# A change to a kernel

A Trainium2 kernel in raw Bass. Each change is traced through the code before it is run; then its result is given, and at the end why.

## The inputs

From the reference program:

~~~python
kernel_name = 'mk_conv_seq_d1_conv_nhwc768_1b4fcf'
_drawn_inputs = setup_inputs
def setup_inputs(seed: int = 0):
    np.random.seed(seed)
    _w = jnp.asarray
    def _rec_inputs():
        import jax
        import jax.numpy as jnp
        _gk = jax.random.key(seed)
        x = -4.65e-05 + 0.9999 * jax.random.normal(jax.random.fold_in(_gk, 1), (4, 128, 128, 768), jnp.float32)
        return x
    x = _rec_inputs()
    def _L0_conv_setup():
        import jax, jax.numpy as jnp
        import numpy as np
        HIDDEN = 768
        NUM_BLOCKS = 8
        BLOCK = HIDDEN // NUM_BLOCKS
        FACTOR = 1
        LAMBDA = 0.01
        SCALE = 0.02
        def _softshrink(v, lam):
            return jnp.sign(v) * jnp.maximum(jnp.abs(v) - lam, 0.0)
        key = jax.random.key(seed)
        k0, k1, k2, k3, k4 = jax.random.split(key, 5)
        B, H, W, C = (4, 128, 128, HIDDEN)
        x = jax.random.normal(k0, (B, H, W, C), dtype=jnp.float32)
        w1 = SCALE * jax.random.normal(k1, (2, NUM_BLOCKS, BLOCK, BLOCK * FACTOR), dtype=jnp.float32)
        b1 = SCALE * jax.random.normal(k2, (2, NUM_BLOCKS, BLOCK * FACTOR), dtype=jnp.float32)
        w2 = SCALE * jax.random.normal(k3, (2, NUM_BLOCKS, BLOCK * FACTOR, BLOCK), dtype=jnp.float32)
        b2 = SCALE * jax.random.normal(k4, (2, NUM_BLOCKS, BLOCK), dtype=jnp.float32)
        return {'x': x, 'w1': w1, 'b1': b1, 'w2': w2, 'b2': b2}
    _L0_conv_all = _L0_conv_setup()
    _L0_conv_in = {k: v for k, v in _L0_conv_all.items() if k in ('w1', 'b1', 'w2', 'b2', )}
    del _L0_conv_all
    return {
        "x": x,
        "L0_conv_w1": _L0_conv_in["w1"],
        "L0_conv_b1": _L0_conv_in["b1"],
        "L0_conv_w2": _L0_conv_in["w2"],
        "L0_conv_b2": _L0_conv_in["b2"],
    }
def setup_inputs(seed=0):
    import zlib
    import numpy as np
    out = dict(_drawn_inputs(seed))
    spreads = {}
    factors = {'L0_conv_b1': 8.0}
    for name, (base, spread) in spreads.items():
        noise = np.random.default_rng([zlib.crc32(name.encode()), seed]).standard_normal(out[name].shape)
        drawn = base * np.exp(spread * noise) if base else spread * noise
        out[name] = jnp.asarray(drawn.astype(out[name].dtype))
    for name, factor in factors.items():
        out[name] = (out[name] * factor).astype(out[name].dtype)
    return out
~~~

## The kernel

This version passes the check below. Parts that the changes do not touch are left out, as marked.

~~~python
from contextlib import ExitStack
import numpy as np
import concourse.bass as bass
from concourse import mybir
F32 = mybir.dt.float32
F32R = mybir.dt.float32r
ALU = mybir.AluOpType
ACT = mybir.ActivationFunctionType
IMAGES, SIZE, HIDDEN, BLOCKS = 4, 128, 768, 8
BLOCK = HIDDEN // BLOCKS
UNITS = IMAGES * BLOCKS
# ... lines 12 to 21 stand in the diff
THIRD = BLOCK // 3
SPREAD = SIZE // 4
A_ROWS = 4
NA = TILE_ROWS // A_ROWS
CHUNK = 4
NQ = BLOCK // CHUNK
# ... lines 28 to 30 left out
NF = NQ - LATE
F_SLOTS = [(0, HALF + 1), (HALF + 1, SIZE)]
PIECES = [(1, 11), (12, 23), (24, 35), (36, 47)]
NP = len(PIECES)
FOLD_ROWS = 6
NFOLD = 2 * NP
A_ORDER = [g for t in range(NP) for b in range(3) for g in ((t, b), (2 * NP - 1 - t, b))]
# ... lines 38 to 49 left out
def slot_rows():
    rows = [0] * SIZE
# ... lines 52 to 57 left out
def sum_rows(b):
    own = [image_row(j) for j in range(TILE_ROWS)]
    spread = [4 * i + 2 for i in range(SPREAD)]
    last = spread[SPREAD // 2:]
    if b == 0:
        last = last[-1:] + last[:-1]
    return spread[:SPREAD // 2] + own + last
A_ACT = [at for at in range(NA) if at % 2 == 0 or at == NA - 3]
A_DVE = [at for at in range(NA) if at not in A_ACT]
EARLY = 18
INNER = (48, 81)
SEGMENTS = [(0, 0, BLOCK, 0, 0), (0, BLOCK, SIZE, 1, 0), (1, 0, HALF, 1, SIZE - BLOCK), (1, HALF, SIZE, 0, 0),
            (2, 0, BLOCK - HALF, 0, HALF), (2, BLOCK - HALF, SIZE, 1, 0)]
W2_COLUMNS = [tile * 2 * BLOCK for tile, *_ in SEGMENTS]
# ... lines 72 to 77 left out
    even, odd = np.zeros((SIZE, SIZE)), np.zeros((SIZE, SIZE))
# ... lines 79 to 98 left out
def fourier_mlp(nc, x, w1, b1, w2, b2, dft, out):
    with ExitStack() as ctx:
        def sb(name, shape, dtype=F32):
            return ctx.enter_context(nc.sbuf_tensor(name, shape, dtype))
        def sem(name):
            return ctx.enter_context(nc.semaphore(name))
        xs = [sb(f"x{i}", [SIZE, TILE_ROWS, SIZE]) for i in range(2)]
        spectrum = sb("spectrum", [SIZE, SIZE * PITCH])
        U = spectrum[:, :].rearrange("p (s j) -> p s j", j=PITCH)
        whole = [sb(f"whole{i}", [SIZE, 2, SIZE, 2]) for i in range(2)]
        halved = [sb(f"halved{i}", [SIZE, SIZE, 2]) for i in range(2)]
        mixed = [sb(f"mixed{i}", [SIZE, 2, 2, 2 * BLOCK]) for i in range(2)]
        hidden = [sb(f"hidden{i}", [SIZE, 2, 2, SIZE]) for i in range(2)]
        middle = [sb(f"middle{i}", [SIZE, 2, SIZE]) for i in range(2)]
        excess = sb("excess", [SIZE, BLOCK, 8])
        real_kw = sb("real_kw", [SIZE, BLOCK, 6])
        sums_high, sums_low = (sb(f"sums_{x}", [SIZE, RING, SIZE, CHUNK], F32R) for x in ("high", "low"))
        doubled = sb("doubled", [SIZE, FOLD_ROWS, SIZE])
        mats = sb("mats", [SIZE, 7 * SIZE])
        iw_high, iw_low = (sb(f"iw_{x}", [SIZE, 2, SIZE], F32R) for x in ("high", "low"))
        w1_whole = [sb(f"w1_whole{i}", [SIZE, 2, BLOCK]) for i in range(2)]
        w1_halved = [sb(f"w1_halved{i}", [SIZE, 2, BLOCK]) for i in range(2)]
        w2t = [sb(f"w2t{i}", [SIZE, 6 * BLOCK]) for i in range(2)]
# ... lines 122 to 132 stand in the diff
            return psum[0:p, i, 0:n]
# ... lines 134 to 145 stand in the diff
        def bank_d(s):
            pair = psum[:, 4 + 2 * (s % 2):6 + 2 * (s % 2), :].rearrange("p y n -> p (y n)")
            return pair.rearrange("p (q n) -> p q n", q=8)[:, :, 0:BLOCK]
        def rows_d(s):
            return 8 if None not in GROUPS[s] else 6
        def parts_d(s):
            return bank_d(s).rearrange("p q c -> p c q")[:, :, 0:rows_d(s)]
        bank_flip = bank(0, SIZE, 2 * BLOCK).rearrange("p (k c) -> p k c", k=2)
        def bank_e(q):
            return bank(4 + q % E_BANKS).rearrange("p (c h) -> p h c", h=SIZE)
        def bank_f(q):
            return bank(F_BANKS[q % len(F_BANKS)] if q < NF else 2 + q - NF).rearrange("p (h c) -> p h c", c=CHUNK)
        def spread_sums(q):
            first = bank_f(q)[:, 0]
            return bass.AP(first.tensor, first.offset, [first.ap[0], [(SIZE - SPREAD // 2) * CHUNK, 2], [CHUNK, SPREAD // 2], [1, CHUNK]])
        def spread_part(t, q):
            b, c = divmod(q * CHUNK, THIRD)
            second = (MIDDLE, MIDDLE + 2, MIDDLE + 1)[b]
            first = t[:, b, BLOCK + c:BLOCK + c + CHUNK]
            return bass.AP(first.tensor, first.offset, [first.ap[0], [(second - b) * SIZE, 2], [3 * SIZE, SPREAD // 2], [1, CHUNK]])
        x_loaded = [[sem(f"x_loaded{i}_{p}") for p in range(NP)] for i in range(2)]
        half_set, x_halved = sem("half_set"), sem("x_halved")
# ... lines 168 to 174 stand in the diff
        padding_set = sem("padding_set")
        w_negated = sem("w_negated")
        middle_done = sem("middle_done")
        u_zeroed = sem("u_zeroed")
        early_gathered, first_halved = sem("early_gathered"), sem("first_halved")
        whole_gathered, halved_gathered = sem("whole_gathered"), sem("halved_gathered")
        a_done, act_copied, dve_copied = sem("a_done"), sem("act_copied"), sem("dve_copied")
# ... lines 182 to 188 stand in the diff
        pool_steps, dve_sums = sem("pool_steps"), sem("dve_sums")
        unfold_even, unfolded = sem("unfold_even"), sem("unfolded")
        block = ctx.enter_context(nc.Block())
        PAIRS = UNITS // 2
        UNROLL = 2
        PER_IMAGE = BLOCKS // 2
        def channels(m, par):
            return bass.ds((m % PER_IMAGE) * (2 * BLOCK) + par * BLOCK, BLOCK)
        def pixels(t, m, par):
            return t[m // PER_IMAGE].rearrange("h w c -> w h c")[:, :, channels(m, par)]
        def mirrored(t, lo, hi):
            return t[:, TILE_ROWS - hi:TILE_ROWS - lo + 1, :][:, ::-1, :]
        def transfers(t, view, p):
# ... lines 202 to 214 left out
            if p == 0:
                yield t[:, MIDDLE, 0:BLOCK], view[:, HALF]
                yield t[:, MIDDLE, BLOCK:], view[:, SIZE - 2, 0:THIRD]
        TRANSFERS = [14] + [12] * (NP - 1)
        def columns(s):
            return [k for k, kw in enumerate(GROUPS[s]) if kw is not None]
        def first_parts(lo, hi):
            j = 2 + 2 * GROUPS[0][0]
            return U[:, lo:hi, j:j + 8].rearrange("p s (y c r) -> p c y s r", y=2, c=2)
        def pairs(s):
            return 1 if GROUPS[s][1] is None else 2
        def evict_views(g):
            (t, b), (own, spread) = g, group_slots(*g)
            j = 2 if t < NP else 4
            third = U[b * THIRD:(b + 1) * THIRD, spread:spread + A_ROWS, j:j + SIZE]
# ... lines 230 to 258 stand in the diff
                    sp.dma_start(image, tile).then_inc(x_stored[par][p], 16)
            sp.dma_start(mats[:, :], dft[:, 0:7 * SIZE]).then_inc(mats_loaded, 16)
            sp.dma_start(excess[:, :, :].rearrange("p a b -> p (a b)")[:, 0:2 * SIZE],
# ... lines 262 to 271 stand in the diff
                        if p < NP:
                            store_piece(m, par, p)
                        if p > 0:
# ... lines 275 to 281 stand in the diff
            for par in range(2):
                for p in range(NP):
                    sp.wait_ge(x_stored[par][p], PAIRS * (16 * TRANSFERS[p]))
        @block.gpsimd
        def _(pool):
            def fold(m, par):
                t = xs[par]
                steps = (m * 2 + par - 1) * (2 * NFOLD)
                for i in range(NFOLD):
                    lo, hi = max(i * FOLD_ROWS, 1), i * FOLD_ROWS + (FOLD_ROWS - 1)
                    if i % 2 == 0:
                        pool.wait_ge(x_loaded[par][i // 2], (m + 1) * (16 * TRANSFERS[i // 2]))
                    up, down, twice = t[:, lo:hi + 1, :], mirrored(t, lo, hi), doubled[:, 0:hi + 1 - lo]
# ... lines 295 to 302 left out
                    pool.tensor_tensor(up, up, down, ALU.add).then_inc(pool_steps, 1)
                    pool.wait_ge(pool_steps, steps + 2 * (i + 1))
                    if i == 0:
                        pool.tensor_tensor(odd, t[:, 0, BLOCK:], twice_odd, ALU.subtract)
# ... lines 307 to 313 stand in the diff
            pool.wait_ge(half_set, 1)
            halve(0, 0)
            fold(0, 1)
            with pool.Fori(1, PAIRS) as m:
# ... lines 318 to 323 left out
        def _(act):
            def gather_whole(s):
                w, j = whole[s % 2], 2 + 2 * GROUPS[s][0]
                if s == REAL:
                    re, im = (U[:, :, j:j + 2].rearrange("p s k -> p k s") for j in (2, SIZE + 2))
                    act.activation(w[0:BLOCK, :, :, 0], re[0:BLOCK], ACT.Copy)
                    act.activation(w[BLOCK:SIZE, :, :, 0], im[HALF:BLOCK], ACT.Copy).then_inc(whole_gathered, 1)
                elif s == 0:
                    act.activation(w[0:BLOCK, :, slice(*INNER)], first_parts(*INNER)[0:BLOCK, 0], ACT.Copy).then_inc(whole_gathered, 1)
                elif GROUPS[s][3] is None:
# ... lines 334 to 336 left out
                    act.activation(w[BLOCK:SIZE, 1, :, 0], U[HALF:BLOCK, :, j + 5], ACT.Copy).then_inc(whole_gathered, 1)
                else:
                    parts = U[:, :, j:j + 8].rearrange("p s (y c r) -> p c y s r", y=2, c=2)
                    act.activation(w[0:BLOCK], parts[0:BLOCK, 0], ACT.Copy)
                    act.activation(w[BLOCK:SIZE], parts[HALF:BLOCK, 1], ACT.Copy).then_inc(whole_gathered, 1)
            def gather_halved(s):
                h, j = halved[s % 2], 2 + 2 * GROUPS[s][0]
                if s == REAL:
                    im = U[:, :, SIZE + 2:SIZE + 4].rearrange("p s k -> p k s")
                    act.activation(h[0:HALF, :, 0], im[0:HALF, 0], ACT.Copy)
                    act.activation(h[HALF:SIZE, :, 0], im[0:HALF, 1], ACT.Copy).then_inc(halved_gathered, 1)
                elif GROUPS[s][3] is None:
                    act.activation(h[0:HALF], U[0:HALF, :, j + 2:j + 4], ACT.Copy)
                    act.activation(h[HALF:SIZE, :, 0], U[0:HALF, :, j + 5], ACT.Copy).then_inc(halved_gathered, 1)
                else:
                    parts = U[:, :, j:j + 8].rearrange("p s (y c r) -> p c y s r", y=2, c=2)
                    act.activation(h[0:HALF], parts[0:HALF, 1, 0], ACT.Copy)
                    act.activation(h[HALF:SIZE], parts[0:HALF, 1, 1], ACT.Copy).then_inc(halved_gathered, 1)
            def hide(par, n, s):
                act.wait_ge(c_done, n * NS + (s + 1))
                tiles = hidden[s % 2]
                act.activation(tiles[:, 0, 0:pairs(s)], bank_c[:, 0, 0:pairs(s)], ACT.Relu,
                               bias=b1t[par][:, 0:1]).then_inc(relu_done, 1)
                k = pairs(s) if None not in GROUPS[s] else 1
                act.activation(tiles[:, 1, 0:k], bank_c[:, 1, 0:k], ACT.Relu,
                               bias=b1t[par][:, 2:3]).then_inc(relu_done, 1)
            def exceed(n, s):
                act.wait_ge(d_done, n * NS + (s + 1))
                if s >= 1:
                    act.wait_ge(shrunk, n * NS + s)
                act.activation(excess[:, :, 0:rows_d(s)], parts_d(s), ACT.Relu, bias=over[:, 0:1]).then_inc(excess_done, 1)
            def forward(n):
                for at in A_ACT:
                    act.wait_ge(a_done, n * NA + (at + 1))
                    src = bank_a(at).rearrange("p (s j) -> p s j", s=A_ROWS)
                    rows, third = evict_views(A_ORDER[at])
                    act.activation(rows, src[0:BLOCK], ACT.Copy)
                    act.activation(third, src[BLOCK:], ACT.Copy).then_inc(act_copied, 1)
            def negate(m, par, k):
                act.wait_ge(w_loaded[par], (m + 1) * W_LOADS * 16)
                parts = [w1_whole[par][BLOCK:SIZE, 0], w1_halved[par][:, 0]]
# ... lines 378 to 384 stand in the diff
                gather_whole(0)
                act.wait_ge(w_loaded[par], (m + 1) * W_LOADS * 16)
                gather_halved(1)
                gather_whole(1)
                for k in range(NS // 2 + 2):
                    odd, even = 2 * k + 1, 2 * k + 2
                    if k > 0 and odd < NS:
                        act.wait_ge(b_done, n * NS + (odd - 1))
                        gather_whole(odd)
                    if k > 0:
                        hide(par, n, even - 4)
                    if k > 1:
                        exceed(n, odd - 4)
                    if k > 0 and odd - 2 < NS:
# ... lines 399 to 406 stand in the diff
                    if k > 0:
                        exceed(n, even - 4)
                    if even < NS:
                        gather_halved(even)
# ... lines 411 to 451 stand in the diff
                    ends, odd = t[:, 0:MIDDLE + 1:MIDDLE, 0:BLOCK], t[:, MIDDLE, BLOCK:]
                    dve.tensor_tensor(ends, ends, ends, ALU.add)
                    dve.tensor_tensor(t[:, 0, BLOCK:], t[:, 0, BLOCK:], odd, ALU.add)
                dve.tensor_tensor(up, up, down, ALU.add).then_inc(dve_sums, 1)
# ... lines 456 to 459 left out
            dve.memset(U[0:BLOCK, HALF + 1:SIZE, 2:4], 0.0).then_inc(u_zeroed, 1)
            def unfold_step(n, par, k):
                x_unit, (lo, hi) = xs[par], PIECES[k // 2]
                up, down = x_unit[:, lo:hi + 1, :], mirrored(x_unit, lo, hi)
                if k == 0:
                    dve.wait_ge(f_added, n * NF + NF)
                    dve.wait_ge(f_late_added, n * LATE + LATE)
                even, odd = x_unit[:, 0, BLOCK:], x_unit[:, MIDDLE, BLOCK:]
                if k % 2 == 0:
                    if k == 0:
                        dve.tensor_tensor(even, even, odd, ALU.add)
                    dve.tensor_tensor(up, up, down, ALU.add).then_inc(unfold_even, 1)
                else:
                    dve.wait_ge(unfold_even, n * NP + (k // 2 + 1))
# ... lines 474 to 493 stand in the diff
                    if len(views) == 3:
                        dve.tensor_copy(views[0], src[0:BLOCK, 0:A_ROWS - 1])
                        dve.tensor_copy(views[1], src[0:BLOCK, A_ROWS - 1:])
                    else:
                        dve.tensor_copy(views[0], src[0:BLOCK])
                    dve.tensor_copy(views[-1], src[BLOCK:]).then_inc(dve_copied, 1)
                    if at in (EARLY - 1, EARLY + 1):
                        dve.wait_ge(act_copied, n * len(A_ACT) + EARLY // 2)
                        dve.wait_ge(dve_copied, n * len(A_DVE) + EARLY // 2)
                        lo, hi = (0, INNER[0]) if at < EARLY else (INNER[1], SIZE)
                        parts = first_parts(lo, hi)
                        dve.tensor_copy(whole[0][0:BLOCK, :, lo:hi], parts[0:BLOCK, 0])
# ... lines 506 to 511 stand in the diff
                dve.tensor_copy(whole[0][BLOCK:SIZE, :, slice(*INNER)], parts[HALF:BLOCK, 1]).then_inc(early_gathered, 1)
                dve.tensor_copy(halved[0][0:HALF, slice(*INNER)], parts[0:HALF, 1, 0])
# ... lines 514 to 520 stand in the diff
                                  ALU.add, ALU.max).then_inc(middle_done, 1)
            def shrink(n, s):
                rows, j = rows_d(s), 2 + 2 * GROUPS[s][0]
                dst = real_kw[:, :, :] if s == REAL else U[:, 0:BLOCK, j:j + rows]
                dve.wait_ge(excess_done, n * NS + (s + 1))
                dve.scalar_tensor_tensor(dst, parts_d(s), LAMBDA, excess[:, :, 0:rows], op0=ALU.add,
# ... lines 527 to 557 stand in the diff
                part = x_unit[:, :, q * CHUNK:(q + 1) * CHUNK]
                dve.scalar_tensor_tensor(part, part, 0.5, bank_f(q)[:, SPREAD // 2:SIZE - SPREAD // 2], op0=ALU.mult, op1=ALU.add)
                part = spread_part(x_unit, q)
                if q == 0:
                    dve.wait_ge(x_halved, n + 1)
                dve.tensor_tensor(part, part, spread_sums(q), ALU.add).then_inc(f_added if q < NF else f_late_added, 1)
            def inverse(par, n):
                for batch in range(0, NQ, BATCH):
                    for q in range(batch, batch + BATCH):
                        dve.wait_ge(high_copied, n * NQ + (q + 1))
                        dve.tensor_tensor(sums_low[:, q % RING], bank_e(q), sums_high[:, q % RING],
                                          ALU.subtract).then_inc(low_copied, 1)
                    for q in range(batch - BATCH, batch):
                        if q >= 0:
                            add(par, n, q)
            def forward_next(n, m, par):
                forward(n)
                for q in range(NF, NQ):
                    add(1 - par, n - 1, q)
            def body(loop, unit, last=False):
                m, par = loop * UNROLL + (unit + 1) // 2, (unit + 1) % 2
                n = m * 2 + par
# ... lines 580 to 588 stand in the diff
                    body(loop, unit)
            for unit in range(2 * UNROLL - 1):
                body(PAIRS // UNROLL - 1, unit, last=unit == 2 * UNROLL - 2)
            inverse(1, UNITS - 1)
            for q in range(NF, NQ):
                add(1, UNITS - 1, q)
            for k in range(2 * NP):
                unfold_step(UNITS - 1, 1, k)
        @block.tensor
        def _(pe):
            def mat(columns):
                return mats[:, columns]
            def stage_a(m, par, n, first, end, end_of=None):
                for at, g in list(enumerate(A_ORDER))[first:end]:
                    if at % (NA // NP) == 0:
                        pe.wait_ge(x_folded[par], m * NFOLD + 2 * (at // (NA // NP) + 1))
                    if at >= AHEAD + 4:
                        if at % 2 == 0:
# ... lines 607 to 619 stand in the diff
                    last.then_inc(a_done, 1)
            def wait_banks_b(n, s):
                if s == 0:
                    pe.wait_ge(f_added, n * NF)
                elif s >= 2:
                    pe.wait_ge(b_copied, n * NS + (s if s > 2 else 1))
            def stage_b_whole(par, n, s):
                if s == 0:
                    pe.wait_ge(w_negated, (n + 1) * W_SIGNS)
# ... lines 629 to 632 left out
                for k in columns(s):
                    last = pe.matmul(bank_b(s, k), whole[s % 2][:, k // 2, :, k % 2], w1_whole[par][:, :, :].rearrange("p r o -> p (r o)"),
                                     start=s % 2 == 0 and k % 2 == 0, stop=s % 2 == 1, skip_group_check=True)
                if s % 2 == 1:
                    last.then_inc(b_done, 1)
            def stage_b_halved(par, n, s):
                if s % 2 == 1:
                    wait_banks_b(n, s)
                if s == 0:
                    pe.wait_ge(first_halved, n + 1)
                else:
                    pe.wait_ge(halved_gathered, n * (NS - 1) + s)
                for i in range(2):
                    for y in range(2):
                        if i + 2 * y in columns(s):
                            rows = slice(y * HALF, (y + 1) * HALF)
                            last = pe.matmul(bank_b(s, i + 2 * y), halved[s % 2][rows, :, i],
                                             w1_halved[par][rows, :, :].rearrange("p r o -> p (r o)"),
                                             start=s % 2 == 1 and i == 0, stop=s % 2 == 0, skip_group_check=True)
                if s % 2 == 0:
                    last.then_inc(b_done, 1)
            def stage_c(n, s):
                pe.wait_ge(b_copied, n * NS + (s + 1))
# ... lines 656 to 660 left out
                for i in range(pairs(s)):
                    flat = mixed[s % 2][:, i].rearrange("p y o -> p (y o)")
                    out = [bank_c[:, 0, i], middle_c[:, i], bank_c[:, 1, i]]
                    for tile in range(3 if i + 2 in columns(s) else 2):
                        last = pe.matmul(out[tile], flat[:, tile * SIZE:(tile + 1) * SIZE], mat(FH), start=True, stop=True)
                last.then_inc(c_done, 1)
            def sums_d(s, k):
                return bank_d(s)[:, 2 * k:2 * k + 2]
# ... lines 669 to 682 stand in the diff
                    if k == 2:
                        pe.wait_ge(relu_done, n * (2 * NS) + (2 * s + 2))
                    last = pe.matmul(sums_d(s, k), hidden[s % 2][:, k // 2, k % 2], w2_tile(par, slice(0, SIZE), 2 * (k // 2)),
                                     start=False, stop=s % 2 == 1, skip_group_check=True)
                if s % 2 == 1:
                    last.then_inc(d_done, 1)
            def stage_d_middle(par, n, s):
                pe.wait_ge(middle_done, n * NS + (s + 1))
                for i in range(2):
                    for y in range(2):
                        if i + 2 * y in columns(s):
                            rows = slice(y * HALF, (y + 1) * HALF)
                            last = pe.matmul(sums_d(s, i + 2 * y), middle[s % 2][rows, i], w2_tile(par, rows, 1),
                                             start=False, stop=s % 2 == 0, skip_group_check=True)
                if s % 2 == 0:
                    last.then_inc(d_done, 1)
            def flip(n):
                pe.wait_ge(b_copied, n * NS + NS)
                pe.wait_ge(shrunk, n * NS + (REAL + 1))
                pe.matmul(bank_flip, mat(FLIP_RE), real_kw[:, :, 0::4].rearrange("p c k -> p k c"), start=True, stop=False)
                pe.matmul(bank_flip, mat(FLIP_IM), real_kw[:, :, 1::4].rearrange("p c k -> p k c"), start=False, stop=True).then_inc(flip_done, 1)
            def stage_e(n, q):
                if q == 0:
                    pe.wait_ge(shrunk, n * NS + NS)
                    pe.wait_ge(flip_copied, n + 1)
                if q >= E_BANKS:
                    pe.wait_ge(low_copied, n * NQ + (q - E_BANKS + 1))
                for i in range(CHUNK):
                    last = pe.matmul(bank_e(q)[:, :, i], U[:, q * CHUNK + i, 4:], mat(IH_FIRST if q * CHUNK < THIRD else IH), start=True, stop=True)
                last.then_inc(e_done, 1)
            def stage_f(n, q):
                pe.wait_ge(low_copied, n * NQ + (q + 1))
                if len(F_BANKS) <= q < NF:
                    pe.wait_ge(f_added, n * NF + (q - len(F_BANKS) + 1))
                for j, (lo, hi) in enumerate(F_SLOTS):
# ... lines 718 to 720 left out
                    last = pe.matmul(out, iw_low[:, j], high, start=False, stop=True)
                last.then_inc(f_done, 1)
            def layers(par, n):
                for k in range(NS // 2 + 2):
                    odd, even = 2 * k - 1, 2 * k
                    if 0 < odd < NS:
                        stage_b_whole(par, n, odd)
                    if k > 0:
                        stage_c(n, even - 2)
                    if k > 1:
                        stage_d_outer(par, n, odd - 2)
                    if 0 < odd < NS:
                        stage_c(n, odd)
                    if k > 0:
                        if even >= NS:
# ... lines 736 to 743 stand in the diff
                        stage_b_halved(par, n, even)
# ... lines 745 to 752 stand in the diff
            def inverse(n):
                for batch in range(0, NQ, BATCH):
                    for q in range(batch, batch + BATCH):
                        stage_e(n, q)
                    for q in range(batch - BATCH, batch):
                        if q >= 0:
                            stage_f(n, q)
            def late(n):
                for q in range(NF, NQ):
                    stage_f(n, q)
            def body(loop, unit):
                m, par = loop * UNROLL + unit // 2, unit % 2
                n = m * 2 + par
                layers(par, n)
                stage_a(m + par, 1 - par, n + 1, 0, AHEAD)
                inverse(n)
                stage_a(m + par, 1 - par, n + 1, AHEAD, NA, end_of=n)
# ... lines 770 to 776 stand in the diff
                    body(loop, unit)
            for unit in range(2 * UNROLL - 1):
                body(PAIRS // UNROLL - 1, unit)
            layers(1, UNITS - 1)
            inverse(UNITS - 1)
# ... lines 782 to 794 left out
~~~

## The check

Each version is built for the chip and then run in the instruction-level simulator with its race detector on. The run must end, and the outputs must be finite and agree with the reference within bounds. A version can fail by a data race, a semaphore race, a deadlock, NaN or inf, wrong values, a read of memory that it has not written, or a refusal by the build. The simulator fills memory that was never written with NaN and refuses most reads of bytes that still belong to an earlier tile.

## Change 1, to the kernel above

~~~diff
--- before.py
+++ after.py
@@ -12,10 +12,10 @@
 HALF = SIZE // 2
 LAMBDA = 0.01
 FW_EVEN, FW_ODD, FH, IH, IH_FIRST, FLIP_RE, FLIP_IM, IW_COS, IW_SIN = (slice(SIZE * i, SIZE * (i + 1)) for i in range(9))
-GROUPS = [(1, 2, 3, 4), (0, None, HALF, None)] + [tuple(range(k, k + 4)) for k in range(5, HALF - 3, 4)]
+GROUPS = [(1, 2, 3, 4), (5, 6, 7, 8), (0, None, HALF, None)] + [tuple(range(k, k + 4)) for k in range(9, HALF - 3, 4)]
 GROUPS += [(HALF - 3, HALF - 2, HALF - 1, None)]
 NS = len(GROUPS)
-REAL = 1
+REAL = 2
 PITCH = SIZE + 4
 TILE_ROWS = 3 * SIZE // 4
 MIDDLE = TILE_ROWS // 2
@@ -122,11 +122,6 @@
         over = sb("over", [SIZE, 1])
         half = sb("half", [SIZE, 1])
         b1t = [sb(f"b1t{i}", [SIZE, 3]) for i in range(2)]
-        LOW_ROW = 32
-        b2t = [sb(f"b2t{i}", [LOW_ROW + 1, 2 * BLOCK]) for i in range(2)]
-        b2_high = sb("b2_high", [LOW_ROW + 1, 2 * BLOCK], F32R)
-        b2_parts = sb("b2_parts", [SIZE, 2 * BLOCK], F32R)
-        picks = sb("picks", [SIZE, SIZE], F32R)
         b2_rows = [sb(f"b2_rows{i}", [SIZE, 2, BLOCK]) for i in range(2)]
         psum = ctx.enter_context(nc.psum_tensor("psum", [SIZE, 8, 512], F32))
         def bank(i, p=SIZE, n=512):
@@ -134,12 +129,17 @@
         E_BANKS, F_BANKS = 3, [0, 1, 7]
         AHEAD = 2
         def bank_a(at):
-            return bank(2 + at if at < AHEAD else 4 + (at + 1) % 4)
+            return bank(2 + at if at < AHEAD else (4, 7, 5, 6)[(at - AHEAD) % 4])
         def banks_b(s):
             return 6 if s == 1 else 0
         def bank_b(s, k):
+            if s == 1:
+                return bank_d(s)[:, 2 * k:2 * k + 2]
             return bank(banks_b(s) + k // 2)[:, (k % 2) * 2 * BLOCK:(k % 2 + 1) * 2 * BLOCK]
-        def both_b(s):
+        def both_b(s, i=None):
+            if s == 1:
+                return psum[:, banks_b(s):banks_b(s) + 2, 4 * i * SIZE // 2:4 * (i + 1) * SIZE // 2].rearrange(
+                    "p y (r n) -> p y r n", r=2)[:, :, :, 0:BLOCK]
             return psum[:, banks_b(s):banks_b(s) + 2, 0:4 * BLOCK].rearrange("p y (i o) -> p i y o", i=2)
         bank_c = bank(2).rearrange("p (y i h) -> p y i h", y=2, i=2)
         middle_c = bank(3, SIZE, 2 * SIZE).rearrange("p (i h) -> p i h", i=2)
@@ -168,7 +168,7 @@
         x_folded = [sem(f"x_folded{i}") for i in range(2)]
         x_stored = [[sem(f"x_stored{i}_{p}") for p in range(NP)] for i in range(2)]
         w_loaded = [sem(f"w_loaded{i}") for i in range(2)]
-        W_LOADS = 7 + 3 * len(SEGMENTS) + 3
+        W_LOADS = 7 + 3 * len(SEGMENTS) + 1
         W_SIGNS = 2 + len(NEGATED)
         mats_loaded, iw_loaded = sem("mats_loaded"), sem("iw_loaded")
         iw_split = sem("iw_split")
@@ -182,7 +182,7 @@
         b_done, b_copied = sem("b_done"), sem("b_copied")
         c_done, relu_done = sem("c_done"), sem("relu_done")
         d_done, excess_done, shrunk = sem("d_done"), sem("excess_done"), sem("shrunk")
-        b2_split, seeded = sem("b2_split"), sem("seeded")
+        seeded = sem("seeded")
         flip_done, flip_copied = sem("flip_done"), sem("flip_copied")
         e_done, high_copied, low_copied = sem("e_done"), sem("high_copied"), sem("low_copied")
         f_done, f_added, f_late_added = sem("f_done"), sem("f_added"), sem("f_late_added")
@@ -230,29 +230,27 @@
             if g == (2 * NP - 1, 0):
                 return U[0:BLOCK, own:own + A_ROWS - 1, j:j + SIZE], U[0:BLOCK, HALF:HALF + 1, 2:SIZE + 2], third
             return U[0:BLOCK, own:own + A_ROWS, j:j + SIZE], third
+        def load_w(engine, m, par):
+            blk = (m % PER_IMAGE) * 2 + par
+            def put(dst, src):
+                engine.dma_start(dst, src).then_inc(w_loaded[par], 16)
+            put(w1_whole[par][0:BLOCK], w1[:, blk].rearrange("r i o -> i r o"))
+            for t, lo, rows in ((w1_whole, BLOCK, slice(HALF, BLOCK)), (w1_halved, 0, slice(0, HALF)),
+                                (w1_halved, HALF, slice(0, HALF))):
+                for half in range(2):
+                    put(t[par][lo:lo + rows.stop - rows.start, half], w1[half ^ 1, blk, rows])
+            for (tile, lo, hi, r, c), col in zip(SEGMENTS, W2_COLUMNS):
+                rows = slice(c, c + hi - lo)
+                for half in range(2):
+                    put(w2t[par][lo:hi, col + half * BLOCK:col + (half + 1) * BLOCK], w2[half ^ r, blk, rows])
+                with nc.allow_non_contiguous_dma(reason="a bias on each partition"):
+                    put(b1t[par][lo:hi, tile:tile + 1], b1[r, blk, rows].unsqueeze(1))
+            put(b2_rows[par][:, :, :], b2[:, blk].partition_broadcast(SIZE))
         @block.sync
         def _(sp):
             def load_piece(m, par, p):
                 for tile, image in transfers(xs[par], pixels(x, m, par), p):
                     sp.dma_start(tile, image).then_inc(x_loaded[par][p], 16)
-            def load_w(m, par):
-                blk = (m % PER_IMAGE) * 2 + par
-                def put(dst, src):
-                    sp.dma_start(dst, src).then_inc(w_loaded[par], 16)
-                put(w1_whole[par][0:BLOCK], w1[:, blk].rearrange("r i o -> i r o"))
-                for t, lo, rows in ((w1_whole, BLOCK, slice(HALF, BLOCK)), (w1_halved, 0, slice(0, HALF)),
-                                    (w1_halved, HALF, slice(0, HALF))):
-                    for half in range(2):
-                        put(t[par][lo:lo + rows.stop - rows.start, half], w1[half ^ 1, blk, rows])
-                for (tile, lo, hi, r, c), col in zip(SEGMENTS, W2_COLUMNS):
-                    rows = slice(c, c + hi - lo)
-                    for half in range(2):
-                        put(w2t[par][lo:hi, col + half * BLOCK:col + (half + 1) * BLOCK], w2[half ^ r, blk, rows])
-                    with nc.allow_non_contiguous_dma(reason="a bias on each partition"):
-                        put(b1t[par][lo:hi, tile:tile + 1], b1[r, blk, rows].unsqueeze(1))
-                put(b2_rows[par][:, :, :], b2[:, blk].partition_broadcast(SIZE))
-                for row in (0, LOW_ROW):
-                    put(b2t[par][row:row + 1, :].rearrange("p (r c) -> p r c", r=2), b2[:, blk].unsqueeze(0))
             def store_piece(m, par, p):
                 sp.wait_ge(unfolded, (m * 2 + par) * NP + (p + 1))
                 for tile, image in transfers(xs[par], pixels(out, m, par), p):
@@ -262,10 +260,9 @@
                          dft[:, 7 * SIZE:]).then_inc(iw_loaded, 16)
             for p in range(NP):
                 load_piece(0, 0, p)
-            load_w(0, 0)
             for p in range(NP):
                 load_piece(0, 1, p)
-            load_w(0, 1)
+            load_w(sp, 0, 1)
             with sp.Fori(0, PAIRS - 1) as m:
                 for par in range(2):
                     for p in range(NP + 1):
@@ -275,7 +272,7 @@
                             sp.wait_ge(x_stored[par][p - 1], (m + 1) * (16 * TRANSFERS[p - 1]))
                             load_piece(m + 1, par, p - 1)
                         if p == 0:
-                            load_w(m + 1, par)
+                            load_w(sp, m + 1, par)
             for par in range(2):
                 for p in range(NP):
                     store_piece(PAIRS - 1, par, p)
@@ -307,7 +304,7 @@
                     pool.tensor_tensor(down, up, twice, ALU.subtract).then_inc(x_folded[par], 1)
             def halve(n, par):
                 part = xs[par][:, :, BLOCK:]
-                pool.wait_ge(a_done, n * NA + NA)
+                pool.wait_ge(first_halved, n + 1)
                 pool.tensor_tensor(part, part, half[:, :].unsqueeze(2).broadcast_to([SIZE, TILE_ROWS, THIRD]),
                                    ALU.mult).then_inc(x_halved, 1)
             pool.memset(half[:, :], 0.5).then_inc(half_set, 1)
@@ -378,7 +375,7 @@
                 parts += [w2t[par][lo:hi, col:col + BLOCK] for lo, hi, col in NEGATED]
                 for part in parts[2 * k:2 * k + 2]:
                     act.activation(part, part, ACT.Copy, scale=-1.0).then_inc(w_negated, 1)
-            def layers(m, par, n, last):
+            def layers(m, par, n):
                 act.wait_ge(u_zeroed, n + 2)
                 act.wait_ge(act_copied, (n + 1) * len(A_ACT))
                 act.wait_ge(dve_copied, (n + 1) * len(A_DVE))
@@ -399,8 +396,6 @@
                         hide(par, n, odd - 2)
                     if k > 0 and odd < NS:
                         gather_halved(odd)
-                    if 0 <= k - NS // 4 < W_SIGNS // 2 and not last:
-                        negate(m + par, 1 - par, k - NS // 4)
                     if even < NS:
                         act.wait_ge(b_done, n * NS + (even - 1))
                         gather_whole(even)
@@ -411,41 +406,39 @@
                 act.wait_ge(flip_done, n + 1)
                 act.activation(U[:, 0:BLOCK, SIZE + 2:].rearrange("p c k -> p k c"), bank_flip,
                                ACT.Copy).then_inc(flip_copied, 1)
-            def inverse(n):
+            def inverse(n, m=None, par=None):
                 for q in range(NQ):
+                    if m is not None and q in (12, 14, 16):
+                        negate(m, par, (q - 12) // 2)
                     act.wait_ge(e_done, n * NQ + (q + 1))
                     act.activation(sums_high[:, q % RING], bank_e(q), ACT.Copy).then_inc(high_copied, 1)
-            def body(loop, unit, last=False):
+            def body(loop, unit):
                 m, par = loop * UNROLL + (unit + 1) // 2, (unit + 1) % 2
                 n = m * 2 + par
-                inverse(n - 1)
+                inverse(n - 1, m, par)
                 forward(n)
-                layers(m, par, n, last)
+                layers(m, par, n)
+            load_w(act, 0, 0)
+            forward(0)
             for k in range(W_SIGNS // 2):
                 negate(0, 0, k)
-            forward(0)
-            layers(0, 0, 0, False)
+            layers(0, 0, 0)
             with act.Fori(0, PAIRS // UNROLL - 1) as loop:
                 for unit in range(2 * UNROLL):
                     body(loop, unit)
             for unit in range(2 * UNROLL - 1):
-                body(PAIRS // UNROLL - 1, unit, last=unit == 2 * UNROLL - 2)
+                body(PAIRS // UNROLL - 1, unit)
             inverse(UNITS - 1)
         @block.vector
         def _(dve):
             dve.memset(over[:, :], -LAMBDA).then_inc(padding_set, 1)
-            dve.memset(b2_parts[:, :].bitcast(F32), 0.0).then_inc(padding_set, 1)
-            dve.memset(picks[:, :].bitcast(F32), 0.0).then_inc(padding_set, 1)
-            dve.wait_ge(padding_set, 3)
-            for row in (0, LOW_ROW):
-                dve.memset(picks[row:row + 1, :].bitcast(F32), 1.0).then_inc(padding_set, 1)
             iw = excess[:, :, :].rearrange("p a b -> p (a b)")[:, 0:2 * SIZE].rearrange("p (a b) -> p a b", a=2)
             dve.wait_ge(iw_loaded, 16)
             dve.tensor_copy(iw_high[:, :, :], iw).then_inc(iw_split, 1)
             dve.wait_ge(iw_split, 1)
             dve.tensor_tensor(iw_low[:, :, :], iw, iw_high[:, :, :], ALU.subtract).then_inc(iw_split, 1)
-            t = xs[0]
-            for i, (lo, hi) in enumerate(PIECES):
+            def fold_first(i):
+                t, (lo, hi) = xs[0], PIECES[i]
                 up, down = t[:, lo:hi + 1, :], mirrored(t, lo, hi)
                 dve.wait_ge(x_loaded[0][i], 16 * TRANSFERS[i])
                 if i == 0:
@@ -474,20 +467,10 @@
                     if k == 1:
                         dve.scalar_tensor_tensor(odd, odd, -2.0, even, op0=ALU.mult, op1=ALU.add)
                     dve.scalar_tensor_tensor(down, down, -2.0, up, op0=ALU.mult, op1=ALU.add).then_inc(unfolded, 1)
-            def split_bias(m, par, k):
-                n = m * 2 + par
-                if k == 0:
-                    dve.wait_ge(w_loaded[par], (m + 1) * W_LOADS * 16)
-                    dve.tensor_copy(b2_parts[0:1, :], b2t[par][0:1, :]).then_inc(b2_split, 1)
-                elif k == 1:
-                    dve.tensor_copy(b2_high[LOW_ROW:, :], b2t[par][LOW_ROW:, :]).then_inc(b2_split, 1)
-                else:
-                    dve.wait_ge(b2_split, n * 3 + 2)
-                    dve.tensor_tensor(b2_parts[LOW_ROW:LOW_ROW + 1, :], b2t[par][LOW_ROW:, :], b2_high[LOW_ROW:, :],
-                                      ALU.subtract).then_inc(b2_split, 1)
-            def forward(n):
-                dve.memset(U[0:BLOCK, 0:HALF + 1, SIZE + 2:SIZE + 4], 0.0).then_inc(u_zeroed, 1)
-                for at in A_DVE:
+            def forward(n, first=0, end=NA):
+                if first == 0:
+                    dve.memset(U[0:BLOCK, 0:HALF + 1, SIZE + 2:SIZE + 4], 0.0).then_inc(u_zeroed, 1)
+                for at in [at for at in A_DVE if first <= at < end]:
                     dve.wait_ge(a_done, n * NA + (at + 1))
                     src = bank_a(at).rearrange("p (s j) -> p s j", s=A_ROWS)
                     views = evict_views(A_ORDER[at])
@@ -506,6 +489,8 @@
                         dve.tensor_copy(whole[0][BLOCK:SIZE, :, lo:hi], parts[HALF:BLOCK, 1]).then_inc(early_gathered, 1)
                         for y in range(2):
                             dve.tensor_copy(halved[0][y * HALF:(y + 1) * HALF, lo:hi], parts[0:HALF, 1, y])
+                if end < NA:
+                    return
                 dve.wait_ge(act_copied, (n + 1) * len(A_ACT))
                 dve.wait_ge(dve_copied, (n + 1) * len(A_DVE))
                 parts = first_parts(*INNER)
@@ -514,7 +499,13 @@
                 dve.tensor_copy(halved[0][HALF:SIZE, slice(*INNER)], parts[0:HALF, 1, 1]).then_inc(first_halved, 1)
             def mix(n, s):
                 dve.wait_ge(b_done, n * NS + (s + 1))
-                dve.tensor_copy(mixed[s % 2][:, 0:pairs(s)], both_b(s)[:, 0:pairs(s)]).then_inc(b_copied, 1)
+                if s == 1:
+                    for i in range(2):
+                        flat = mixed[s % 2][:, i].rearrange("p y (r o) -> p y r o", r=2)
+                        copied = dve.tensor_copy(flat, both_b(s, i))
+                else:
+                    copied = dve.tensor_copy(mixed[s % 2][:, 0:pairs(s)], both_b(s)[:, 0:pairs(s)])
+                copied.then_inc(b_copied, 1)
             def hide_middle(par, n, s):
                 dve.wait_ge(c_done, n * NS + (s + 1))
                 dve.tensor_scalar(middle[s % 2][:, 0:pairs(s)], middle_c[:, 0:pairs(s)], b1t[par][:, 1:2], 0.0,
@@ -527,31 +518,33 @@
                                          op1=ALU.min).then_inc(shrunk, 1)
             def seed(par, n, s):
                 k = rows_d(s) // 2
-                dve.wait_ge(shrunk, n * NS + (s - 1))
+                if s == 1:
+                    dve.wait_ge(b_copied, n * NS + 2)
+                elif s >= 2:
+                    dve.wait_ge(shrunk, n * NS + (s - 1))
                 dve.tensor_copy(bank_d(s).rearrange("p (k r) c -> p k r c", r=2)[:, 0:k],
                                 b2_rows[par][:, :, :].unsqueeze(1).broadcast_to([SIZE, k, 2, BLOCK])).then_inc(seeded, 1)
             def layers(m, par, n, first, last):
                 mix(n, 0)
+                seed(par, n, 0)
                 for k in range(1, NS // 2 + 2):
                     odd, even = 2 * k - 1, 2 * k
                     if odd < NS:
                         mix(n, odd)
                     hide_middle(par, n, even - 2)
-                    if k <= 2 * NP and not first:
-                        unfold_step(n - 1, 1 - par, k - 1)
+                    if 2 <= k <= 2 * NP + 1 and not first:
+                        unfold_step(n - 1, 1 - par, k - 2)
                     if k > 1:
                         shrink(n, odd - 2)
                     if odd < NS:
                         hide_middle(par, n, odd)
-                    if 1 < k and odd < NS:
+                    if odd < NS:
                         seed(par, n, odd)
                     if even < NS:
                         mix(n, even)
                     shrink(n, even - 2)
                     if even < NS:
                         seed(par, n, even)
-                    if 0 <= k - NS // 4 < 3 and not last:
-                        split_bias(m + par, 1 - par, k - NS // 4)
             def add(par, n, q):
                 x_unit = xs[par]
                 dve.wait_ge(f_done, n * NQ + (q + 1))
@@ -580,9 +573,14 @@
                 inverse(1 - par, n - 1)
                 forward_next(n, m, par)
                 layers(m, par, n, False, last)
-            for k in range(3):
-                split_bias(0, 0, k)
-            forward(0)
+            fold_first(0)
+            forward(0, 0, 4)
+            fold_first(1)
+            forward(0, 4, 12)
+            fold_first(2)
+            forward(0, 12, 20)
+            fold_first(3)
+            forward(0, 20)
             layers(0, 0, 0, True, False)
             with dve.Fori(0, PAIRS // UNROLL - 1) as loop:
                 for unit in range(2 * UNROLL):
@@ -607,13 +605,13 @@
                             pe.wait_ge(act_copied, n * len(A_ACT) + (at // 2 - 1))
                         else:
                             pe.wait_ge(dve_copied, n * len(A_DVE) + (at // 2 - 1))
-                    elif end_of is not None and at == AHEAD:
+                    elif end_of is not None and at == AHEAD + 1:
                         pe.wait_ge(f_added, end_of * NF + (NF - 1))
-                    elif end_of is not None and at > AHEAD + 1:
-                        pe.wait_ge(low_copied, end_of * NQ + (NQ + at - AHEAD - 3))
+                    elif end_of is not None and at >= AHEAD:
+                        pe.wait_ge(low_copied, end_of * NQ + (NQ - 2 if at == AHEAD else NQ + at - AHEAD - 3))
                     for i, j in enumerate(group_rows(*g)):
                         last = pe.matmul(bank_a(at)[:, i * SIZE:(i + 1) * SIZE], xs[par][:, j, :],
-                                         mat(FW_EVEN if g[0] < NP else FW_ODD), start=True, stop=True)
+                                         mat(FW_EVEN if g[0] < NP else FW_ODD), start=i == 0, stop=True, skip_group_check=True)
                         if j == MIDDLE:
                             last = pe.matmul(bank_a(at)[0:BLOCK, i * SIZE:(i + 1) * SIZE], xs[par][:, j, 0:BLOCK],
                                              mat(FW_EVEN), start=True, stop=True)
@@ -669,14 +667,7 @@
             def w2_tile(par, rows, tile):
                 return w2t[par][rows, tile * 2 * BLOCK:(tile + 1) * 2 * BLOCK].rearrange("p (r c) -> p r c", r=2)
             def start_d(n, s):
-                if s >= 2:
-                    pe.wait_ge(seeded, n * (NS - 2) + (s - 1))
-                    return
-                pe.wait_ge(b2_split, n * 3 + 3)
-                bias = b2_parts[:, :].rearrange("p (r c) -> p r c", r=2).unsqueeze(1).broadcast_to([SIZE, 2, 2, BLOCK])
-                for y in range(2):
-                    pe.matmul(bank_d(s)[:, 4 * y:4 * y + 4].rearrange("p (k r) c -> p k r c", r=2), picks[:, :], bias,
-                              start=True, stop=False, skip_group_check=True)
+                pe.wait_ge(seeded, n * NS + (s + 1))
             def stage_d_outer(par, n, s):
                 pe.wait_ge(relu_done, n * (2 * NS) + (2 * s + 1))
                 for k in columns(s):
@@ -736,8 +727,6 @@
                             flip(n)
                         start_d(n, even - 2)
                         stage_d_outer(par, n, even - 2)
-                    if odd == 1:
-                        start_d(n, odd)
                     if even < NS:
                         stage_b_whole(par, n, even)
                     if even < NS:
@@ -745,8 +734,7 @@
                     if k > 0:
                         stage_d_middle(par, n, even - 2)
                     if 0 < odd < NS:
-                        if odd > 1:
-                            start_d(n, odd)
+                        start_d(n, odd)
                         stage_d_middle(par, n, odd)
                     if odd + 2 < NS:
                         stage_b_halved(par, n, odd + 2)
@@ -770,7 +758,7 @@
                 late(n)
             pe.wait_ge(iw_split, 2)
             pe.wait_ge(mats_loaded, 16)
-            pe.wait_ge(padding_set, 5)
+            pe.wait_ge(padding_set, 1)
             stage_a(0, 0, 0, 0, NA)
             with pe.Fori(0, PAIRS // UNROLL - 1) as loop:
                 for unit in range(2 * UNROLL):
~~~

### Trace

1. Hunks in order.
- GROUPS/REAL: the real group moves from index 1 to 2; NS unchanged; buffers `whole`, `halved`, `U`, `real_kw`.
- `b2t`, `b2_high`, `b2_parts`, `picks` removed.
- `bank_a` order becomes (4,7,5,6); `bank_b` for s=1 uses the `bank_d(1)` layout in banks 6 and 7; `both_b` takes `i`.
- `W_LOADS` 7+18+1.
- `b2_split` removed; `seeded` kept.
- `load_w` hoisted and takes an engine; unit 0 is loaded by act, the rest by sp.
- `halve` waits `first_halved` instead of `a_done`.
- act: `negate` moves into `inverse` at q 12, 14, 16.
- dve: `fold_first(i)` interleaved with `forward(0, …)`; `mix` has an s=1 form; `seed` covers s=0 and 1; `unfold_step` shifts by one k.
- pe: `end_of` waits change; the stage A start flag becomes `i == 0`; `start_d` becomes one wait; `padding_set` 1.

2. GROUPS counts. Before: 1-4, real, range(5,61,4) with 14 entries, last: NS=17. After: 1-4, 5-8, real, range(9,61,4) with 13 entries, last: 17. kw 5..8 is covered once. A parity question follows: group REAL is now s=2, even. In `stage_b_whole`, start is `s%2==0 and k%2==0`; in halved, start is `s%2==1 and i==0`. For s=2, columns are k=0 and 2 (GROUPS `(0,None,64,None)`), both even, so whole sets start on each of the two banks. Halved then runs for i=0, y=0,1. Order for even s: whole before halved (`stage_b_whole(even)`, `stage_b_halved(even)`); for odd: halved first, then whole. This agrees with stop flags and `b_done`.

3. s=1 in stage B: now four columns in banks 6 and 7 through `bank_d(1)`: pair 6:8, viewed as 8 slots of 128, first 96 used. Slot 2k..2k+1, k=0,1 in bank 6, k=2,3 in bank 7. The matmul output [128,2,96] has 192 elements and rhs is 192 flat: sizes agree. Halved start at i==0: y=0 k=0 bank 6, y=1 k=2 bank 7. Each clears its whole bank over 128 partitions; i=1 (k=1,3) finds clear bits and overwrites. Whole then accumulates. Sound, and after this, bits are set on exactly the columns bank_d(1) uses.

4. Seeded D for s=1: `seed` writes b2 to `bank_d(1)` and matmuls with `start=False` accumulate where bits are set. Bits at slots 0..7, first 96 of 128 columns, were set by stage B s=1: all eight slots, matching rows_d(1)=8. That is the purpose of the special layout. For s=0: bank_d(0) is banks 4 and 5. Bits there come from stage A, banks 4 and 5, all 512 columns via four 128-wide matmuls. `start=i==0` clears the bank and the other three overwrite with bits set, on 128 partitions. The `j==MIDDLE` matmul with `start=True` on rows 0:BLOCK would clear bits of the bank over quadrants 0-2.

5. The MIDDLE matmul: the earlier version issued start=True per i; now the group containing j=MIDDLE at slot i issues the first matmul, then one with start=True into partitions 0..95, clearing the bank's bits there and setting only column block i. Later i in the group set their own bits, but blocks before i would have their bits clear over quadrants 0-2. If this group falls in bank 4 or 5 and is the last one there before `seed(0)`, the seed is overwritten. Which at? Within `A_ORDER`, the MIDDLE row position comes from `group_rows`, a left-out line; NA=24 and the last groups at=18..23 are t=3 and 2*NP-1-3=4, b 0..2. Even at hold t=3, odd at hold t=4. MIDDLE=48=row of t=4 perhaps, as 12 rows per t. The bank of at: index (at-2)%4 in (4,7,5,6): at=18→4, 19→7, 20→5, 21→6, 22→4, 23→7. So the last users are bank 4: at 22, bank 5: at 20, bank 6: 21, bank 7: 23. Banks 4 and 5 are only ever used by even at, which is t<NP, the even rows. In `evict_views`, `g == (2*NP-1, 0)` has odd rows with an extra slot HALF row in column j=2, the real row. With t=7 being (0's partner), at=1, in bank 3. That is the group whose fourth row differs: row MIDDLE or 0. At=1 is far from the end, and only bank 3 is touched. So the even/odd bank assignment puts any t≥NP group on 7, 6 or 3. Row MIDDLE in a t<NP group would be at t=0 (row 0 and its companion), at=0, bank 2. Either way not the last use of 4 or 5, apart from an unseen placement.

6. Does stage E leave banks 4, 5 in a different state before that? Stage A comes after inverse E; its writes at 22 and 20 come last: bits all set. Stage E uses 4,5,6, F uses 0,1,7, and late F uses 2+q-NF (banks 2, 3). Late F runs after stage A, off 4 and 5. So bits in banks 4, 5 are set at seed(0). For s≥2, banks alternate; D never clears, so bits stay. REAL s=2 uses six rows of bank_d(0): fine.

7. WAR for seed(0). `seed(par,n,0)` follows `mix(n,0)`, which waits `b_done` n*NS+1; that comes after PE finished stage A. Banks 4, 5 must have been read by act (even at: A_ACT includes even at and at 21). `forward` on dve waits `act_copied` (n+1)*len(A_ACT) before its final gathers. Closed by `dve.wait_ge(act_copied, (n + 1) * len(A_ACT))`. First program pass goes via `forward(0,20)`, end=NA, so same.

8. Seed(1) waits `b_copied, n*NS+2`, produced by its own mix(n,1). Placed after `hide_middle(odd)`; start_d(n,1) in PE at k=1 is before `stage_d_middle(n,1)`. PE order at k=1: stage_b_whole(1), stage_c(0), stage_c(1), start_d(0), stage_d_outer(0), stage_b_whole(2), ..., stage_d_middle(0), start_d(1), stage_d_middle(1). DVE at k=1: mix 1, hide_middle 0, hide_middle 1, seed 1 (seeded 2), mix 2, shrink 0, seed 2. Seed 1 needs only mix 1; no cycle. `stage_c(n,1)` precedes and hide_middle(1) waits c_done. seeded counts: order 0,1,2,… one per s, NS in total; `n*NS+(s+1)` agrees. At k=9 for NS=17: odd=17 no seed, even=18 none; last seed s=16 at k=8. Closed.

9. wait_banks_b for s=1 has no wait; banks 6, 7 at first halved s=1. Called where? `stage_b_halved(odd+2)` at k=0 gives s=1. Prior users: stage A at 21 (bank 6, copied by ACT as 21=NA-3) and 23 (bank 7, DVE). It then waits `halved_gathered n*(NS-1)+1`, and act's `layers` waits act_copied and dve_copied in full before gathering. F's bank 7: `add` f_added n*NF waited at s=0; q<NF only. Closed. For s=3, banks 0,1 with s>2: b_copied n*NS+3, i.e. mix 2. For s=2: b_copied ≥ n*NS+1, mix 0 done. Fits.

10. mix s=1: `both_b(s,i)`: psum[:,6:8, 256i:256(i+1)] viewed r=2, n=128, [:96] → [p,2,2,96]; 4*i*64=256i. bank_b(1,k) with k=i+2y lies at slots 2k: k=0 bank 6 column 0, k=1 column 256, k=2 bank 7 column 0. So (y,i) agrees. `flat = mixed[:, i]` [p,2,192]→[p,y,2,96]. Only the second copy increments; the first precedes on the same strict-FIFO engine. The second completing implies the first had completed, as both are Vector operations in order, and the race model takes in-order completion (the code did likewise with several copies before `dve_copied`).

11. Wait accounting in stage A with end_of: new banks: at=2→4, 3→7, 4→5, 5→6. E banks: q%3: 4→q%3==0, 5→1, 6→2; NQ=24. Last user of bank 4: q=21, bank 5: 22, bank 6: 23. DVE low reads: low_copied ≥ q+1: bank 4 needs 22, 5 needs 23, 6 needs 24. Code: at=2: NQ-2=22 ok; at=4: 24+4-2-3=23 ok; at=5: 24 ok. at=3 (bank 7): `f_added` ≥ NF-1. Unchanged value; bank 7 is q%3==2 of F below NF; NF=NQ-LATE; with two late banks LATE is 2, NF=22, q=20 is last on bank 7, add count 21=NF-1. Closed. ACT reads of E banks precede low_copied by high_copied. The `elif` on `at >= AHEAD` is met only when at<AHEAD+4: matches. PE order: inverse's loop issues F for the last batch where? `late` holds NF on. f_added≥21 needs F(20) issued before at=3; `inverse` issues F below NQ-BATCH, and `late` the rest. Before, at==2 held this wait; now at=3, later, so weaker against deadlock. But at=2 now waits low_copied 22 earlier: DVE low copies of the last batch come before the last adds; E(21) has been issued. Fine.

12. at≥6 waits: even: act_copied n*len+at/2-1; at=6 (bank 4) reuses at=2: evens 0,2 copied =2: 6/2-1=2 ok. at=7 dve: at=3 must be copied: 1,3=2 and 7//2-1=2 ok. Later, at=21 is in A_ACT, reused bank of 17; odd count 9 = at 1..17, 21//2-1=9 ok. at=23 reuses 19: 10=odd 1..19 ok. at=22 reuses 18: act order 0..18 even =10; 10 ok. A distance of 4 keeps same parity. Good.

13. `negate` in `inverse(n-1, m, par)` at q 12: target unit (m,par), same buffers as before; waits w_loaded (m+1)*W_LOADS*16. Loads for m+1,par on sp are issued at p==0 of Fori after store_piece(m,par,0), which waits `unfolded` n*NP+1. Unfolded for unit n-2 happens during layers(n-1); inverse(n-1) follows, so no deadlock. Are the weights free when load_w overwrites? unfolded(n-2) in layers n-1 is well after unit n-2's D. b1t, b2_rows too. Loads for the next same-par unit: b2_rows[par] read by seed of n-2, done. W_LOADS: 1+6+12... put counts: 1, 6, 6×(2+1)=18, 1: 26=7+18+1.

W_SIGNS: three negates k=0..2 cover six parts if W_SIGNS=6; `w_negated (n+1)*W_SIGNS`. Previously W_SIGNS//2 negates; NEGATED is unseen, 2+4=6 fits SEGMENTS with r=1 halves. The prologue's range W_SIGNS//2 must equal 3; if 6, closed.

DVE `seed` reads b2_rows with no direct w_loaded wait: order through mix(0)'s b_done ← PE w_negated ← act's w_loaded, full count. Transitive. hide_middle likewise. Pre-loop par 1 load by sp; unit 0 load by act. w_loaded[0] has increments from act then sp; sp's first after unfolded(0), after act's waits complete. Ordered.

14. `halve(n,par)`: now waits first_halved n+1; halve multiplies xs columns BLOCK: after stage A reads. first_halved n+1 is after act_copied and dve_copied totals, which follow a_done NA. Ordered, transitively. x_halved consumer is later in add. Was the delay a cycle? In unit 0 DVE increments first_halved without need of pool, and pool issues each later unit's `fold` before its `halve`. Fine.

15. Prologue: fold_first(0) then forward(0,0,4): PE stage_a at 0..5 waits x_folded[0] or dve_sums? `pe.wait_ge(x_folded[par], m*NFOLD+2*(at//6+1))`: at 0..5 need 2, from fold_first(0). fold_first(1) needed for at 6; forward(0,0,4) handles at 1,3 (both piece 0). Then forward(4,12) at 5,7,9,11: fold 1 covers 6..11. forward(12,20): 13..19 odd; fold 2 covers 12..17; at 19 needs fold_first(3), since 18//6=3 requires x_folded 8. DVE blocks at at=19 waiting a_done 20 while fold_first(3) comes afterwards. Is 19 in A_DVE? A_ACT excludes odd but 21; 19 is in A_DVE. `forward(0, 12, 20)` gives 13,15,17,19. And TILE_ROWS=96, A_ROWS=4, NA=24, NP=4: NA//NP=6. at=18: waits 2*(3+1)=8. x_folded[0] before fold_first(3): who increments it?

16. The fold_first tail is left out; with NFOLD=8 and m=0, fold waits are for 8 over 4 pieces, two per piece if DVE does each. Pool's `fold` for par 0 unit 0 is not called (`fold(0, 1)` first, after `halve(0,0)`, which waits first_halved 1). So x_folded[0] reaches 8 only by fold_first(3), or by increments of larger size in unseen lines. PE at at=18 waits for 8, DVE at at=19 waits a_done 20. EARLY=18: at 17 does the gather, 19 another, waiting act_copied 9.

17. Recheck for a miscount: x_folded from DVE could total 8 by two per piece; 2*(at//6+1) yields 2,4,6,8. Then a_done ≤18 before fold 3. For at=5 in forward(4,12): needs piece 0 only. at=19 certainly needs piece 3. Unless fold_first's increments run ahead, a cycle: PE waits fold_first(3), DVE waits a_done 20. But check the forward range as the author meant: 4 <6, 12 = end of piece 1, 20 > 18. With forward(0,4,12) after fold 1 at most 11, ok. forward(0,12,20) after fold_first(2) exceeds 17.

18. Does the modulus mean A_ORDER's pieces? The wait depends on at alone: `at // (NA // NP)`. 19//6=3. Confirmed. PE's wait happens at `at % 6 == 0`, at=18. Yes, blocked before a_done 19.

19. Weighing. The bank, count and seed changes check out. The prologue has DVE waiting at at=19 for a stage A that needs the fold DVE issues next, on every schedule. The only doubt is the left-out end of `fold_first`, whose increments on x_folded[0] are not printed. Forecast: a deadlock in the first unit, before any other fault could be met.

Verdict before the run: it deadlocks (chance of passing: 7 in 100).

### Result

The version deadlocked.

~~~text
DeadlockException: Deadlock detected!
simulate(): machine quiescent with 30 timeline(s) still parked — deadlock:
  core 0 I-1510: parked on SemWait { wait: SyncWait { sync_type: semaphore, id: 130, ant_name: Some("first_halved"), wait_mode: sem_ge_imm, wait_value: Some(1), wait_reg: None }, receive_overhead_ns: 35 }
  core 0 I-16603: parked on SemWait { wait: SyncWait { sync_type: semaphore, id: 155, ant_name: Some("unfolded"), wait_mode: sem_ge_reg, wait_value: None, wait_reg: Some("SP_tmp_189") }, receive_overhead_ns: 0 }
  core 0 I-1789: parked on SemWait { wait: SyncWait { sync_type: semaphore, id: 133, ant_name: Some("a_done"), wait_mode: sem_ge_imm, wait_value: Some(19), wait_reg: None }, receive_overhead_ns: 8 }
[cut]
~~~

## Trying a fix

Steps 15 and 18 found it. `a_done` at 19 is ACT's wait for `at` 18; the pool's `first_halved` at 1 waits on DVE's unfinished `forward`. The message is cut before DVE and PE. The split at 20 must become 18, ahead of `fold_first(3)`.

~~~diff
--- before.py
+++ after.py
@@ -579,7 +579,7 @@
             forward(0, 4, 12)
             fold_first(2)
-            forward(0, 12, 20)
+            forward(0, 12, 18)
             fold_first(3)
-            forward(0, 20)
+            forward(0, 18)
             layers(0, 0, 0, True, False)
             with dve.Fori(0, PAIRS // UNROLL - 1) as loop:
~~~

With the split at 18, DVE copies only 13, 15 and 17 before `fold_first(3)`, and all three need the first three pieces alone. The gather at 17 needs nine ACT and nine DVE copies, which groups 0 to 17 supply. Group 19 then moves to the last call, so no copy is lost or repeated. The remaining risk is a fault in the later layers that the deadlock hid, in the seeded banks or the weight loads; their printed counts agree. Chance of passing: 80 in 100.

The patched version passed the check.

The pass confirms that the split at 20 closed the cycle and that no second fault stood behind it in the simulator; the patched version was not run on a chip. It cures the fault. Nothing real is given up: the copy of group 19 could not run before `fold_first(3)` anyway, and the interleaved prologue stays. The split at 12 needs no mending, since group 11 needs only the second piece.

## Why change 1 failed

On one in-order engine, an instruction that another engine's progress needs has to stand ahead of the wait for that progress. The rule comes from the code's waits and from the Trainium skill's tensor and PSUM pages: VectorE is strict FIFO and matmuls run in program order. The older kernel was protected by its loop over all of `PIECES` before `forward(0)`. A chip would hang too (not run).

The trace in hindsight. Steps 15 to 18 decided it, and they hold: group 19 belongs to `A_DVE`, and the wait before group 18 asks for the last piece. Recounted, the 17 groups, 26 loads, seed counts and bank reuse waits hold.

Step 16 rested on the left-out end of `fold_first`; the deadlock settles that its earlier calls do not bring `x_folded[0]` to 8. Step 5 guessed where row MIDDLE falls, step 11 took LATE as 2, and step 13 took W_SIGNS as 6. The patched version's pass raises no objection to them in the simulator, but does not prove the guesses.

To carry over. When a prologue interleaves producer pieces with a consumer loop on one in-order engine, compute for each range's last index which piece the other engine's wait demands, and check that this piece is issued before it.
